# A change to a kernel

A Trainium2 kernel in raw Bass. Each change is traced through the code before it is run; then its result is given, and at the end why.

## The inputs

The reference program's inputs, by name, type and shape:

~~~text
L0_attn_a_x: float32 [4, 512, 256]
L0_attn_a_log_decay: float32 [16]
L0_attn_a_Wq: float32 [256, 256]
L0_attn_a_Wk: float32 [256, 256]
L0_attn_a_Wv: float32 [256, 256]
L0_attn_a_Wo: float32 [256, 256]
L0_attn_a_Wg1: float32 [256, 16]
L0_attn_a_Wg2: float32 [16, 256]
L0_attn_a_norm_w: float32 [256]
L0_attn_b_Wq: float32 [256, 256]
L0_attn_b_Wk: float32 [256, 64]
L0_attn_b_Wv: float32 [256, 64]
L0_attn_b_Wout: float32 [256, 256]
L0_ffn_gate_weight: float32 [32, 256]
L0_ffn_gate_up_proj: float32 [32, 192, 256]
L0_ffn_down_proj: float32 [32, 256, 96]
~~~

## The kernel

This version passes the check below. Parts that the changes do not touch are left out, as marked.

~~~python
from contextlib import ExitStack, contextmanager
import concourse.bass as bass
import numpy as np
from concourse import mybir
F32 = mybir.dt.float32
F32R = mybir.dt.float32r
I32 = mybir.dt.int32
U32 = mybir.dt.uint32
ALU = mybir.AluOpType
ACT = mybir.ActivationFunctionType
AX = mybir.AxisListType
P = 128
B, N, D = 4, 512, 256
TT = N // P
NT = B * TT
KD = D // P
H, HD = 16, 16
KV = 4
G = H // KV
PAD = 32
# ... lines 21 to 33 stand in the diff
AREA = 4 * TT * H * HD + TT * QKV + 3 * 4 * TT * KV * HD
PASSES = (("hi", "hi"), ("hi", "lo"), ("lo", "hi"))
@contextmanager
def signals(nc):
    given = []
    def sem(name):
        given.append(nc.alloc_semaphore(name))
        return given[-1]
    yield sem
    nc.clear_and_free_semaphores(given)
    nc.all_engine_barrier()
class Area:
    def __init__(self, nc, ctx, name, columns):
        ctx.enter_context(nc.sbuf_tensor(name, [P, columns], F32))
        self.nc, self.name, self.end = nc, name, nc.sbuf_base
        self.start = self.end - 4 * columns
class Placer:
    def __init__(self, area, use):
        self.area, self.use, self.at = area, use, area.start
# ... lines 53 to 58 left out
def loaded_parts(nc, ctx, name, shape):
    hi = ctx.enter_context(nc.sbuf_tensor(f"{name}_hi", shape, F32R))
    area = Area(nc, ctx, f"{name}_area", int(np.prod(shape[1:])))
    return Parts(hi, Placer(area, name).take("lo", shape, F32R)), Placer(area, name).take("raw", shape, F32)
class Steps:
    def __init__(self, eng, sem, base=0):
        self.eng, self.sem, self.base, self.n = eng, sem, base, 0
# ... lines 66 to 68 left out
    def settle(self):
        self.eng.wait_ge(self.sem, self.base + self.n)
class Parts:
    def __init__(self, hi, lo):
        self.hi, self.lo = hi, lo
# ... lines 74 to 76 left out
    pairs = [(s, m, sp, mp) for s, m in zip(stationary, moving) for sp, mp in PASSES]
    for i, (s, m, sp, mp) in enumerate(pairs):
        last = nc.tensor.matmul(out, s.hi if sp == "hi" else s.lo, m.hi if mp == "hi" else m.lo,
                                start=start and i == 0, stop=stop and i == len(pairs) - 1,
                                skip_group_check=True)
    return last
def lightning(nc, X, ident, ps, d, routing, xs_dram, tables_loaded, first_loads, x_loaded):
    HH = H // KD
    QUADS = H // 4
    UNITS = QUADS * TT
    HT2 = TT // 2
    W = HT2 * P
    STEPS_AHEAD = UNITS // 2
    DRAIN = 11
    FINAL = 2 * QUADS + 2
    BY_ACT = 40
    with ExitStack() as ctx:
        signal = ctx.enter_context(signals(nc))
        def sb(n, shape, dt=F32):
            return ctx.enter_context(nc.sbuf_tensor(f"a_{n}", shape, dt))
        def sem(n):
            return signal(f"a_{n}")
# ... lines 99 to 112 left out
        left = sb("left", [P, 1])
# ... lines 114 to 120 left out
        xn = sb("xn", [P, HT2, D])
        xt = parts("xt", [P, KD, W])
        q_t = sb("q_t", [P, KD, N])
        k_t = sb("k_t", [P, KD, N])
# ... lines 125 to 143 left out
        norm = Norm(nc, sb, signal, "a_ln", xn, HT2)
# ... lines 145 to 161 left out
        y_ready, y_added = sem("y_ready"), sem("y_added")
        bank_front, banks_route, bank_y, bank_turned = 0, [ps[:, 1, :]] * 4, 2, 3
# ... lines 164 to 170 left out
        block = ctx.enter_context(nc.Block())
# ... lines 172 to 175 left out
        def first(b):
            return isinstance(b, int) and b == 0
# ... lines 178 to 187 left out
        def scatters_at(unit):
            for f in range(B - 1):
                at = 2 * (unit - (f + 1) * UNITS - FINAL - routing.PLACED)
                if 0 <= at < routing.ALL:
                    yield f, at
                    yield f, at + 1
# ... lines 194 to 214 left out
        def _(sp):
            first_loads(sp, 0)
            sp.dma_start(ident[:, :], d["ident"]).then_inc(ident_loaded, 16)
            for _, raw, src in early:
                sp.dma_start(raw[:, :, :], src.rearrange("p (k n) -> p k n", k=KD)).then_inc(early_loaded, 16)
            for dst, src in consts:
                sp.dma_start(dst[:, :], src).then_inc(const_loaded, 16)
            for _, raw, src in late:
                sp.dma_start(raw[:, :, :], src.rearrange("p (k n) -> p k n", k=KD)).then_inc(late_loaded, 16)
            first_loads(sp, 1)
# ... lines 225 to 400 left out
            def finish(n, q, b):
                c = TT * b + n
                if q == 0 and exists(c - 1):
                    act.wait_ge(o_ready, c)
                    if some(c - 2):
                        act.wait_ge(o_turned, c - 2)
                    nc.scalar.copy(o_t[:, (n - 1) % 2, :], ps[:, bank_o, :]).then_inc(o_sb, 1)
                if q == 3 and exists(c - 2):
                    act.wait_ge(og_turned, c - 1)
                    if some(c - 2):
                        act.wait_ge(y_ready, c - 2)
                    nc.scalar.copy(og_t.hi[:, :, :],
                                   ps[:, bank_y, 0:D].rearrange("p (k n) -> p k n", k=KD)).then_inc(og_hi, 1)
# ... lines 414 to 468 left out
            def finish(n, q, b):
                c = TT * b + n
                if q in (0, 1) and exists(c - 2):
                    heads = slice(q * HH, (q + 1) * HH)
                    pool.wait_ge(ms_ready, c - 1)
                    if some(c - 2):
                        pool.wait_ge(scaled, c - 2)
                    nc.gpsimd.tensor_tensor(rrms[:, heads], ms[:, heads], root[:, heads],
                                            ALU.pow).then_inc(rrms_ready, 1)
                if q == 2 and exists(c - 1):
                    pool.wait_ge(og_ready, c)
                    if some(c - 1):
                        pool.wait_ge(ss_ready, c - 1)
                    nc.gpsimd.tensor_tensor(sq[:, :], og[:, (n - 1) % 2, :], og[:, (n - 1) % 2, :],
                                            ALU.mult).then_inc(sq_ready, 1)
# ... lines 484 to 645 left out
class Norm:
    def __init__(self, nc, take, signal, name, xn, tiles=TT):
        def sb(n, shape):
            return take(f"{name}_{n}", shape, F32)
        def sem(n):
            return signal(f"{name}_{n}")
        self.nc, self.xn, self.tiles = nc, xn, tiles
        self.steps = 2 * tiles + 1
# ... lines 654 to 694 left out
    def high(self, eng, f, k, xt, bank):
        eng.wait_ge(self.turned, KD * f + k + 1)
        self.nc.scalar.copy(xt.hi[:, k, :], bank[:, 0:self.tiles * P]).then_inc(self.hi_ready, 1)
    def low(self, eng, f, k, xt, bank):
        eng.wait_ge(self.hi_ready, KD * f + k + 1)
        self.nc.vector.tensor_tensor(xt.lo[:, k, :], bank[:, 0:self.tiles * P], xt.hi[:, k, :].bitcast(F32),
                                     ALU.subtract).then_inc(self.lo_ready, 1)
    def wait_low(self, eng, f, k):
        eng.wait_ge(self.lo_ready, KD * f + k + 1)
class Tables:
    def __init__(self, nc, sb):
        self.upper = sb("upper", [P, P])
        self.ones = sb("ones", [P, P])
        self.w_r = sb("w_r", [P, KD, E])
        self.pad_rows = sb("pad_rows", [P, ROW])
        self.iota = sb("iota", [P, 1])
        self.shift = sb("shift", [P, 1])
        self.dummy = sb("dummy_row", [P, 1])
        self.first = sb("first", [P, E])
        self.expert = sb("expert", [P, CLASSES * E])
        self.first_row = sb("first_row", [P, E])
# ... lines 716 to 721 stand in the diff
    RINGS = 2
    ALL = TT * TOPK
    def __init__(self, nc, take, signal, name, X, ident, tables, rows, xt, tab, pads, index):
        def sb(n, shape, dt=F32):
            return take(f"{name}_{n}", shape, dt)
        def sem(n):
            return signal(f"{name}_{n}")
        self.nc, self.X, self.ident, self.tables = nc, X, ident, tables
        self.rows, self.xt, self.tab, self.pads, self.index = rows, xt, tab, pads, index
# ... lines 731 to 746 left out
        self.ones8 = sb("ones8", [P, CLASSES * E])
        self.cum = sb("cum", [P, TT, TOPK])
# ... lines 749 to 754 left out
        self.rmass = sb("rmass", [P, TT])
        self.rest = sb("rest", [P, TT, E + TOPK])
        self.found = sb("found", [P, TT, E])
# ... lines 758 to 768 stand in the diff
        self.bound = sb("bound", [P, CLASSES, E])
# ... lines 770 to 779 left out
        self.row = sb("row", [P, 1])
# ... lines 781 to 788 left out
        self.scattered = [sem(f"scattered{f}") for f in range(B)]
# ... lines 790 to 801 left out
    def x_rows(self, f):
        return self.rows[:, f % self.RINGS, :, :]
# ... lines 804 to 808 left out
    def scatter(self, pool, f, k, xs):
        t, r = k // TOPK, k % TOPK
        if k == 0:
            pool.wait_ge(self.index_ready, f + 1)
        self.nc.gpsimd.indirect_dma_start(
            xs, bass.IndirectOffsetOnAxis(self.index[:, f, t, r:r + 1].bitcast(U32), 0),
            self.x_rows(f)[:, t, :], None, bounds_check=STORED - 1, oob_is_err=True).then_inc(self.scattered[f], 16)
    def tensor(self, pe, step, f, banks):
        nc, ps = self.nc, banks
# ... lines 818 to 854 left out
    def vector(self, dve, step, f, banks):
        nc, tables = self.nc, self.tables
        steps = Steps(dve, self.vec)
        steps.n = self.vec_n
        def each(v, n):
            return v[:, :, None].broadcast_to([P, TT, n])
# ... lines 861 to 896 left out
        if step == 8:
# ... lines 898 to 912 left out
            nc.vector.tensor_reduce(self.total[:, :], self.best[:, :, :], AX.X,
                                    ALU.add).then_inc(self.chosen_ready, 1)
        if step == 9:
# ... lines 916 to 919 left out
            steps.settle()
# ... lines 921 to 926 stand in the diff
            steps.settle()
            steps(nc.vector.tensor_scalar(self.active[:, :, 1:TOPK], self.cum[:, :, 0:TOPK - 1], KEEP, None,
# ... lines 929 to 934 stand in the diff
            steps(nc.vector.tensor_reduce(self.mass[:, :], self.kept[:, :, :], AX.X, ALU.add))
            steps(nc.vector.tensor_tensor(self.key[:, :, :], self.kept[:, :, :], self.inactive[:, :, :], ALU.add))
# ... lines 937 to 941 left out
            steps(nc.vector.reciprocal(self.rmass[:, :], self.mass_c[:, :]))
# ... lines 943 to 952 stand in the diff
                                  banks[3][:, TT * E:(TT + 2) * E].rearrange("p (c e) -> p c e", e=E)
# ... lines 954 to 958 left out
            nc.vector.tensor_scalar(self.index[:, f, :, :], self.placed8[:, :, :], -1.0, None,
                                    ALU.add).then_inc(self.index_ready, 1)
# ... lines 961 to 963 left out
        for n, (after, tiles) in enumerate(PHASES):
# ... lines 965 to 973 left out
    def count_tiles(self, dve, f):
        nc, tables = self.nc, self.tables
        steps = Steps(dve, self.lst)
        steps.n = self.lst_n
# ... lines 978 to 988 left out
    def list_tiles(self, dve, step, n, tiles):
        nc, tables = self.nc, self.tables
        steps = Steps(dve, self.lst)
        steps.n = self.lst_n
        final = n == len(PHASES) - 1
        Q = (1, 2, CLASSES)[n]
# ... lines 995 to 997 left out
        def each(v, q=Q):
            return v[:, None, :].broadcast_to([P, q, E])
# ... lines 1000 to 1022 left out
        if step == 14:
# ... lines 1024 to 1052 left out
            steps(nc.vector.tensor_copy(self.tab[:, n, 0:1], self.eid[:, :]))
            nc.vector.tensor_tensor(self.tab[:, n, 1:2], self.row[:, :], tables.dummy[:, :], ALU.add).then_inc(self.listed, 1)
# ... lines 1055 to 1077 stand in the diff
            self.nc.vector.tensor_tensor(parts[:, 0:left, :], parts[:, 0:left, :], parts[:, left:2 * left, :],
# ... lines 1079 to 1094 stand in the diff
            return ctx.enter_context(nc.sbuf_tensor(f"{name}_{n}", shape, dt))
        def sem(n):
            return signal(f"{name}_{n}")
        xs = sb("xs", [P, RING, 2, ROW])
        xts = sb("xts", [P, 2, 2 * KD * P])
# ... lines 1100 to 1122 stand in the diff
                routing.wait_tiles(eng, n)
            return nc.values_load(routing.tab[at:at + 1, n, 0:1], engines=[engine], min_val=0, max_val=E - 1,
                                  skip_runtime_bounds_check_because="the tile list is clipped to the experts")
        @block.sync
        def _(sp):
            def load(i):
                u, j = i // 2, i % 2
                n, at = place(i)
                if at == 0:
                    routing.wait_tiles(sp, n)
                    for f in range(PHASES[n][0] + 1):
                        sp.wait_ge(routing.scattered[f], 16 * routing.ALL)
                    if n == LAST:
                        sp.wait_ge(pads_stored, 16 * E)
                if j == 0 and u >= RING:
                    sp.wait_ge(y_ready, u - RING + 1)
                row = nc.values_load(routing.tab[at:at + 1, n, 1:2], engines=[mybir.EngineType.SP], min_val=0,
# ... lines 1140 to 1151 stand in the diff
                for e in range(first, first + count):
                    row = nc.values_load(routing.pads[0:1, e:e + 1], engines=[mybir.EngineType.SP], min_val=0,
                                         max_val=DUMMY - P,
# ... lines 1155 to 1170 stand in the diff
                pe.wait_ge(loaded[u % RING], 32 * (u // RING + 1))
                if u >= 2:
# ... lines 1173 to 1179 left out
            def gate_up(u):
                experts_of = [expert_of(pe, mybir.EngineType.PE, 2 * u + j) for j in range(2)]
# ... lines 1182 to 1248 left out
        def _(dve):
            def gated(u):
# ... lines 1251 to 1256 left out
                nc.vector.tensor_tensor(h[:, u % 2, :, 0:INTER], up, gate[:, u % 2, :, :],
                                        ALU.mult).then_inc(h_ready, 1)
            def weigh(u):
# ... lines 1260 to 1274 stand in the diff
                    gated(u - 1)
# ... lines 1276 to 1282 stand in the diff
                for step, f in steps_at(u):
# ... lines 1284 to 1294 stand in the diff
    UNITS = KV * GROUP
    ROT = D + KV * HD
    HEADS = H + KV
    LAG = 2
    RING = LAG + 1
    LATE = 6
    with ExitStack() as ctx:
        signal = ctx.enter_context(signals(nc))
        def sb(n, shape, dt=F32):
            return ctx.enter_context(nc.sbuf_tensor(f"b_{n}", shape, dt))
        def sem(n):
            return signal(f"b_{n}")
# ... lines 1307 to 1311 left out
        ahead = Placer(area, "b")
        xt = Parts(sb("xt_hi", [P, KD, N], F32R), sb("xt_lo", [P, KD, N], F32R))
# ... lines 1314 to 1337 stand in the diff
        q_hi, k_hi, q_stacked, k_stacked = sem("q_hi"), sem("k_hi"), sem("q_stacked"), sem("k_stacked")
        q_turned, k_turned, q_parts, k_parts = sem("q_turned"), sem("k_turned"), sem("q_parts"), sem("k_parts")
# ... lines 1340 to 1344 left out
        y_ready, y_added = sem("y_ready"), sem("y_added")
        w_loaded, w_hi_done, w_lo_done = sem("w_loaded"), sem("w_hi_done"), sem("w_lo_done")
        VEC = norm.steps + 6 * TT
        FINISH = 10
        bank_values, bank_out = 6, 7
# ... lines 1350 to 1357 stand in the diff
                  (sin[:, :, :].rearrange("p t n -> p (t n)"), d["sin"])]
# ... lines 1359 to 1364 left out
        def first(b):
            return isinstance(b, int) and b == 0
        def last(b):
# ... lines 1368 to 1376 left out
        def steps_at(slot, b):
# ... lines 1378 to 1382 left out
        def slots_of(spans, slot):
            at = 0
            for begin, end, each in spans:
                if begin <= slot < end:
                    return range(at + (slot - begin) * each, at + (slot - begin + 1) * each)
                at += (end - begin) * each
            return range(0)
        def scatters_at(slot, b):
            if b == B - 2:
                for k in slots_of(((2, 10, 1), (17, 29, 2)), slot):
                    yield 0, k
            if last(b):
                for k in slots_of(((0, 10, 1), (12, 23, 2)), slot):
# ... lines 1396 to 1413 stand in the diff
            for b in range(B):
                body(b, b < B - 1)
        @block.sync
        def _(sp):
# ... lines 1418 to 1423 stand in the diff
            load_down(sp)
        @block.tensor
        def _(pe):
            def prepare(slot, f):
                if slot == 6:
                    if not first(f):
                        pe.wait_ge(q_parts, PAIRS * f)
                        pe.wait_ge(k_parts, PAIRS * f)
                    for k in range(KD):
                        norm.turn(pe, f, k, ident, ps[:, 4 + k, :])
                if 9 <= slot < 9 + TT:
                    t = slot - 9
                    if t == 0:
                        norm.wait_low(pe, f, KD - 1)
# ... lines 1438 to 1525 left out
            def finish(slot, b):
                if slot == 3:
                    turn_values(KV - 1, b)
                if slot == 4:
                    turn_heads(0, b)
                if slot == (5 if last(b) else 7):
                    turn_heads(1, b)
                if slot == 6:
                    project(0, b)
                if slot == 9:
                    project(1, b)
# ... lines 1537 to 1567 left out
        def _(act):
# ... lines 1569 to 1589 left out
            def q_out(f, i):
                act.wait_ge(q_turned, PAIRS * f + i + 1)
                nc.scalar.copy(q_t[:, i, :], ps[:, turn_bank(f, i), :]).then_inc(q_parts, 1)
            def finish(slot, b):
                if slot in (5, 8):
                    y = 0 if slot == 5 else 1
                    act.wait_ge(heads_turned, 2 * b + y + 1)
                    if y == 1:
                        act.wait_ge(y_ready, 2 * b + 1)
                    nc.scalar.copy(heads_t.hi[:, :, :],
                                   heads_bank(y, b).rearrange("p (k n) -> p k n", k=KD)).then_inc(heads_hi, 1)
            def body(b, more):
                for u in range(UNITS):
# ... lines 1603 to 1605 left out
                        q_out(b, LATE + u // 2 - 1)
# ... lines 1607 to 1612 stand in the diff
                        last_use = (UNITS - 1 - u) // RING * RING + u
                        act.wait_ge(values_done, UNITS * (b - 1) + last_use + 1)
                    nc.scalar.activation(probs[:, u % RING, :, :], ps[:, 2 * (u % 2):2 * (u % 2) + 2, :], ACT.Exp,
                                         scale=float(HD) ** -0.5).then_inc(exp_done, 1)
# ... lines 1617 to 1630 left out
        def _(pool):
            def prepare(slot, f):
                if slot == 1 and not first(f):
                    norm.invert(pool, f)
                if 11 <= slot < 11 + TT:
                    t = slot - 11
                    pool.wait_ge(qkv_sb, TT * f + t + 1)
                    nc.gpsimd.tensor_tensor(squares[:, t, :], raw[:, t, 0:ROT], raw[:, t, 0:ROT],
                                            ALU.mult).then_inc(squares_done, 1)
# ... lines 1640 to 1643 left out
            def body(b, more):
                for u in range(UNITS):
                    if more:
# ... lines 1647 to 1654 stand in the diff
            routing.exponent(pool)
# ... lines 1656 to 1660 left out
            nc.gpsimd.memset(v_pad[:, :, :, HD:HD + 1], 1.0).then_inc(zeroed, 1)
# ... lines 1662 to 1669 stand in the diff
            half = HD // 2
            def rotate(t, f, steps):
                def table(v, o, n):
                    return v[:, t, None, o:o + n].broadcast_to([P, HEADS, n])
                rows, cos_term, sin_term = (v[:, t, 0:ROT].rearrange("p (h e) -> p h e", e=HD)
# ... lines 1675 to 1686 left out
            def prepare(slot, f, done):
# ... lines 1688 to 1694 stand in the diff
                        dve.wait_ge(q_turned, PAIRS * f)
                    norm.scale(dve, f, x_of(f))
# ... lines 1697 to 1707 left out
                if slot == 15:
                    steps.settle()
                    nc.vector.tensor_scalar(mean_sq[:, 0, :], ssq[:, 0, :], 1.0 / D, 1e-6, ALU.mult, ALU.add)
                    nc.vector.tensor_scalar(mean_sq[:, 1, :], ssq[:, 1, :], 1.0 / (KV * HD), 1e-6, ALU.mult,
                                            ALU.add).then_inc(mean_ready, 1)
# ... lines 1713 to 1778 left out
            def body(b, more):
                done = 0
                for u in range(UNITS):
# ... lines 1782 to 1793 left out
                    for step, f in steps_at(u, b):
                        if step == 0:
# ... lines 1796 to 1807 stand in the diff
                if slot == 5:
# ... lines 1809 to 1813 left out
                                    ALU.subtract).then_inc(w_lo_done, 1)
# ... lines 1815 to 1839 stand in the diff
    with ExitStack() as ctx:
        signal = ctx.enter_context(signals(nc))
        def sb(n, shape, dt=F32):
            return ctx.enter_context(nc.sbuf_tensor(n, shape, dt))
        X = sb("X", [P, NT, D])
        ident = sb("ident", [P, P])
        ps = ctx.enter_context(nc.psum_tensor("ps", [P, 8, N], F32))
        w_gu = sb("w_gu", [P, KD, WIDE])
        area = Area(nc, ctx, "area", AREA)
        w_d = {use: Placer(area, use).take("w_d", [P, E * D], F32) for use in ("f", "g")}
        tables = Tables(nc, sb)
        rows = sb("route_rows", [P, Routing.RINGS, TT, ROW])
# ... lines 1852 to 1870 stand in the diff
        def first_loads(sp, part):
            if part == 0:
                sp.dma_start(X[:, 0:TT, :], x_rows[:, 0:TT, :]).then_inc(x_loaded[0], 16)
                return
            sp.dma_start(X[:, TT:NT, :], x_rows[:, TT:NT, :]).then_inc(x_loaded[1], 16)
            for dst, src in loads:
                sp.dma_start(dst, src).then_inc(tables_loaded, 16)
# ... lines 1878 to 1886 stand in the diff
        def steps_at(u):
            if u < Routing.STEPS:
                yield u, B - 1
        def scatters_at(u, scattered):
            left = (Routing.ALL - scattered) // 2
            if u < left:
                yield B - 2, scattered + 2 * u
                yield B - 2, scattered + 2 * u + 1
            at = 2 * (u - Routing.PLACED)
# ... lines 1896 to 1934 stand in the diff
    out = np.zeros((w.shape[0], n), w.dtype)
    out[:, :w.shape[1]] = w
    return out
def constants():
# ... lines 1939 to 1952 left out
    c["part"] = np.broadcast_to((P * j + 1).astype(f), (P, NT)).copy()
    c["dummy"] = (DUMMY + P * np.maximum(i - 2 * E, 0)).astype(f)[:, None].copy()
# ... lines 1955 to 1962 stand in the diff
    angle = np.arange(N, dtype=f)[:, None] * (f(1.0) / scale)[None, :]
    sin, cos = np.sin(angle), np.cos(angle)
# ... lines 1965 to 1996 left out
~~~

## The check

Each version is built for the chip and then run in the instruction-level simulator with its race detector on. The run must end, and the outputs must be finite and agree with the reference within bounds. A version can fail by a data race, a semaphore race, a deadlock, NaN or inf, wrong values, a read of memory that it has not written, or a refusal by the build. The simulator fills memory that was never written with NaN and refuses most reads of bytes that still belong to an earlier tile.

## Change 1, to the kernel above

~~~diff
--- before.py
+++ after.py
@@ -21,13 +21,17 @@
 E, TOPK, KEEP = 32, 8, 0.8
 INTER = 96
 QKV = D + 2 * KV * HD
-ROW = D + E
+ROW = D + 2 * E
 ROOM = NT * P + P
 DUMMY = E * ROOM
+NOWHERE = 1 << 20
 CLASSES = 4
 COVERED = 96
 STORED = DUMMY + E * P
 PARTS_AT = 212960
+RESULTS = 16
+LATER = 11
+RESULTS_AT = PARTS_AT - RESULTS * 2 * D * 4
 TILES = NT * P * TOPK // P + E
 PHASES = ((1, 32), (2, 32), (3, TILES - 64))
 WIDE = E * 2 * INTER
@@ -716,6 +720,7 @@
         self.carry = sb("carry", [P, E])
         self.whole = sb("whole", [P, NT])
         self.part = sb("part", [P, NT])
+        self.slot = sb("slot", [P, TT])
 class Routing:
     STEPS = 15
     PLACED = 13
@@ -758,11 +763,12 @@
         self.others = self.shift
         self.chosen = sb("chosen", [P, TT, E])
         self.before = sb("before", [P, TT + 1, E])
-        self.place = sb("place", [P, TT, E])
-        self.placed8 = sb("placed8", [P, TT, TOPK])
+        self.place = self.found
+        self.placed8 = self.cum
         self.count = sb("count", [P, 2, E])
         self.real = sb("real", [P, 2, E])
         self.full = sb("full", [P, E, NT])
+        self.nth = self.full[:, 0:TT * E // NT, :].rearrange("p (t a) b -> p t (a b)", t=TT)
         self.covered = sb("covered", [P, CLASSES, E])
         self.whole = sb("whole", [P, E])
         self.begin = sb("begin", [P, CLASSES, E])
@@ -921,6 +927,10 @@
             steps(nc.vector.tensor_tensor(self.renorm[:, :, :], self.best[:, :, :], each(self.rtotal, TOPK),
                                           ALU.mult))
             steps.settle()
+            steps(nc.vector.tensor_tensor_scan(self.nth.rearrange("p t e -> p (t e)"),
+                                               self.ones8[:, 0:TT * E],
+                                               self.chosen[:, :, :].rearrange("p t e -> p (t e)"), 0.0, ALU.mult,
+                                               ALU.add))
             for t in range(TT):
                 steps(nc.vector.tensor_tensor_scan(self.cum[:, t, :], self.ones8[:, 0:TOPK], self.renorm[:, t, :],
                                                    0.0, ALU.mult, ALU.add))
@@ -929,6 +939,9 @@
                                           ALU.is_lt))
             steps.settle()
         if step == 10:
+            steps(nc.vector.scalar_tensor_tensor(out=self.x_rows(f)[:, :, D + E:ROW], in0=self.nth,
+                                                 scalar=float(f * TT * P * TOPK), in1=each(tables.slot, E),
+                                                 op0=ALU.add, op1=ALU.add))
             steps(nc.vector.tensor_tensor(self.kept[:, :, :], self.best[:, :, :], self.active[:, :, :], ALU.mult))
             steps(nc.vector.tensor_scalar(self.inactive[:, :, :], self.active[:, :, :], -1.0, None, ALU.add))
             steps.settle()
@@ -943,10 +956,11 @@
             steps(nc.vector.tensor_tensor(self.found[:, :, :], self.prob[:, :, 0:E], self.rest[:, :, 0:E],
                                           ALU.subtract))
             steps.settle()
-            steps(nc.vector.tensor_tensor(self.x_rows(f)[:, :, D:ROW], self.found[:, :, :], each(self.rmass, E),
+            steps(nc.vector.tensor_tensor(self.x_rows(f)[:, :, D:D + E], self.found[:, :, :], each(self.rmass, E),
                                           ALU.mult))
         if step == 12:
             dve.wait_ge(self.pos_ready, f + 1)
+            steps.settle()
             steps(nc.vector.tensor_tensor(self.place[:, :, :], banks[3][:, 0:TT * E].rearrange("p (t e) -> p t e", e=E),
                                           self.chosen[:, :, :], ALU.mult))
             nc.vector.tensor_copy(self.count[:, :, :],
@@ -1055,23 +1069,35 @@
         self.lst_n = steps.n
     def wait_tiles(self, eng, n):
         eng.wait_ge(self.listed, n + 1)
-class Gather:
+class Results:
     RING = 2
     FOLDS = TOPK.bit_length() - 1
-    def __init__(self, nc, sem, X, parts, index, ys_dram):
-        self.nc, self.X, self.parts, self.index, self.ys_dram = nc, X, parts, index, ys_dram
-        self.fetched = [sem(f"fetched{i}") for i in range(self.RING)]
+    def __init__(self, nc, sem, X, ys, slots, parts, y_dram):
+        self.nc, self.X, self.ys, self.slots, self.parts, self.y_dram = nc, X, ys, slots, parts, y_dram
+        self.scattered = [sem(f"scattered{i}") for i in range(RESULTS)]
+        self.loaded = [sem(f"loaded{i}") for i in range(self.RING)]
         self.folded, self.added = sem("folded"), sem("added")
-    def fetch(self, pool, k):
-        t, r = k // TOPK, k % TOPK
-        if r == 0 and t >= self.RING:
-            pool.wait_ge(self.added, t - self.RING + 1)
-        row = self.index[:, t // TT, t % TT, r:r + 1].bitcast(U32)
-        self.nc.gpsimd.indirect_dma_start(self.parts[:, t % self.RING, r, :], None, self.ys_dram,
-                                          bass.IndirectOffsetOnAxis(row, 0), bounds_check=STORED - 1,
-                                          oob_is_err=True).then_inc(self.fetched[t % self.RING], 16)
+    def at(self, u):
+        return (u - TILES // 2) % RESULTS
+    def wait_free(self, eng, u):
+        if u >= RESULTS:
+            eng.wait_ge(self.scattered[self.at(u)], 32 * (u // RESULTS))
+    def wait_scattered(self, eng, pairs):
+        for u in range(max(0, pairs - RESULTS), pairs):
+            eng.wait_ge(self.scattered[self.at(u)], 32 * (u // RESULTS + 1))
+    def scatter(self, pool, u):
+        i = self.at(u)
+        for j in range(2):
+            self.nc.gpsimd.indirect_dma_start(
+                self.y_dram, bass.IndirectOffsetOnAxis(self.slots[:, i, j:j + 1].bitcast(U32), 0), self.ys[:, i, j, :],
+                None, bounds_check=NT * P * TOPK - 1, oob_is_err=False).then_inc(self.scattered[i], 16)
+    def load(self, sp, t):
+        if t >= self.RING:
+            sp.wait_ge(self.added, t - self.RING + 1)
+        rows = self.y_dram[t * P * TOPK:(t + 1) * P * TOPK, :].rearrange("(p r) n -> p r n", r=TOPK)
+        sp.dma_start(self.parts[:, t % self.RING, :, :], rows).then_inc(self.loaded[t % self.RING], 16)
     def add(self, dve, t):
-        dve.wait_ge(self.fetched[t % self.RING], 16 * TOPK * (t // self.RING + 1))
+        dve.wait_ge(self.loaded[t % self.RING], 16 * (t // self.RING + 1))
         parts, left = self.parts[:, t % self.RING, :, :], TOPK
         for fold in range(self.FOLDS):
             left //= 2
@@ -1079,16 +1105,16 @@
                                          ALU.add).then_inc(self.folded, 1)
             dve.wait_ge(self.folded, self.FOLDS * t + fold + 1)
         self.nc.vector.tensor_tensor(self.X[:, t, :], self.X[:, t, :], parts[:, 0, :], ALU.add).then_inc(self.added, 1)
-def experts(nc, ident, ps, name, routing, w_gu, w_d, xs_dram, ys_dram, gather, steps_at, scatters_at, fetches_at,
-            adds_at, wait_weights):
+def experts(nc, ident, ps, name, routing, w_gu, w_d, xs_dram, results, steps_at, scatters_at, results_at, loads_at,
+            adds_at, out_rows, wait_weights):
     RING = 8
-    OUTS = 4
     PAIRS = TILES // 2
     LAST = len(PHASES) - 1
     GU = 2 * INTER
     FLUSH = 4
     PADS_AT = 20
     PADS = 4
+    LOADED = (COVERED // 2, COVERED // 2, COVERED // 2 + 16, PAIRS)
     with ExitStack() as ctx:
         signal = ctx.enter_context(signals(nc))
         def sb(n, shape, dt=F32):
@@ -1100,23 +1126,20 @@
         gate = sb("gate", [P, 2, 2, INTER])
         h = sb("h", [P, 2, 2, P])
         hts = sb("hts", [P, 2, 2 * P])
-        ys = sb("ys", [P, OUTS, 2, D])
         loaded = [sem(f"loaded{i}") for i in range(RING)]
         turned, xt_sb, gu_ready, silu_done = sem("turned"), sem("xt_sb"), sem("gu_ready"), sem("silu_done")
         h_zero, h_ready, h_turned, ht_sb = sem("h_zero"), sem("h_ready"), sem("h_turned"), sem("ht_sb")
         down_ready, y_ready, pads_stored = sem("down_ready"), sem("y_ready"), sem("pads_stored")
-        y_stored = [sem(f"y_stored{i}") for i in range(OUTS)]
+        out_stored = sem("out_stored")
         bank_x, bank_gu, bank_h, bank_y = (0, 2), (3, 4), 5, (6, 7)
         bank_route = [ps[:, 1, :]] * 4
         starts = [sum(tiles for _, tiles in PHASES[:n]) for n in range(len(PHASES))]
-        assert nc.sbuf_base <= PARTS_AT
+        print(name, nc.sbuf_base, RESULTS_AT)
+        assert nc.sbuf_base <= RESULTS_AT
         block = ctx.enter_context(nc.Block())
         def place(i):
             n = max(n for n, start in enumerate(starts) if start <= i)
             return n, i - starts[n]
-        def wait_stored(eng, pairs):
-            for i in range(OUTS):
-                eng.wait_ge(y_stored[i], 32 * len(range(i, pairs, OUTS)))
         def expert_of(eng, engine, i):
             n, at = place(i)
             if at == 0:
@@ -1140,12 +1163,6 @@
                                      max_val=STORED - P,
                                      skip_runtime_bounds_check_because="the tile list is clipped to the rows")
                 sp.dma_start(xs[:, u % RING, j, :], xs_dram[bass.ds(row, P), :]).then_inc(loaded[u % RING], 16)
-                return row
-            def store(u, rows):
-                sp.wait_ge(y_ready, u + 1)
-                for j in range(2):
-                    sp.dma_start(ys_dram[bass.ds(rows[j], P), :],
-                                 ys[:, u % OUTS, j, :]).then_inc(y_stored[u % OUTS], 16)
             def store_pads(first, count):
                 if first == 0:
                     routing.wait_tiles(sp, LAST)
@@ -1155,16 +1172,28 @@
                                          skip_runtime_bounds_check_because="an expert has at most every token")
                     sp.dma_start(xs_dram[bass.ds(row, P), :],
                                  routing.tables.pad_rows[:, :]).then_inc(pads_stored, 16)
-            held = {}
+            def load_results(t):
+                if t % TT == 0:
+                    results.wait_scattered(sp, LOADED[t // TT])
+                results.load(sp, t)
+                if out_rows is not None and t >= results.RING:
+                    store(t - results.RING)
+            def store(t):
+                sp.wait_ge(results.added, t + 1)
+                sp.dma_start(out_rows[:, t, :], results.X[:, t, :]).then_inc(out_stored, 16)
             wait_weights(sp)
-            for u in range(PAIRS + RING):
+            for u in range(PAIRS + 3 * TT):
                 if u < PAIRS:
-                    held[u] = [load(2 * u), load(2 * u + 1)]
-                if u >= RING:
-                    store(u - RING, held.pop(u - RING))
+                    load(2 * u)
+                    load(2 * u + 1)
                 if PADS_AT <= u < PADS_AT + E // PADS:
                     store_pads(PADS * (u - PADS_AT), PADS)
-            wait_stored(sp, PAIRS)
+                for t in loads_at(u):
+                    load_results(t)
+            if out_rows is not None:
+                for t in range(NT - results.RING, NT):
+                    store(t)
+                sp.wait_ge(out_stored, 16 * NT)
         @block.tensor
         def _(pe):
             def turn(u):
@@ -1260,15 +1289,17 @@
                 experts_of = [expert_of(dve, mybir.EngineType.DVE, 2 * u + j) for j in range(2)]
                 dve.wait_ge(loaded[u % RING], 32 * (u // RING + 1))
                 dve.wait_ge(down_ready, u + 1)
-                if u >= OUTS:
-                    dve.wait_ge(y_stored[u % OUTS], 32 * (u // OUTS))
+                results.wait_free(dve, u)
+                i = results.at(u)
+                for j in range(2):
+                    nc.vector.tensor_copy(results.slots[:, i, j:j + 1], xs[:, u % RING, j, bass.ds(experts_of[j] + D + E, 1)])
                 for j in range(2):
                     share = xs[:, u % RING, j, bass.ds(experts_of[j] + D, 1)]
-                    ins = nc.vector.tensor_scalar(ys[:, u % OUTS, j, :], ps[:, bank_y[u % 2], j * D:(j + 1) * D], share,
+                    ins = nc.vector.tensor_scalar(results.ys[:, i, j, :], ps[:, bank_y[u % 2], j * D:(j + 1) * D], share,
                                                   None, ALU.mult)
                 ins.then_inc(y_ready, 1)
             nc.vector.memset(h[:, :, :, INTER:], 0.0).then_inc(h_zero, 1)
-            for u in range(PAIRS + FLUSH):
+            for u in range(PAIRS + 3 * TT):
                 if 0 <= u - 4 < PAIRS:
                     weigh(u - 4)
                 if 0 <= u - 1 < PAIRS:
@@ -1276,7 +1307,7 @@
                 for step, f in steps_at(u):
                     routing.vector(dve, step, f, bank_route)
                 for t in adds_at(u):
-                    gather.add(dve, t)
+                    results.add(dve, t)
         @block.gpsimd
         def _(pool):
             for u in range(PAIRS + FLUSH):
@@ -1284,11 +1315,12 @@
                     routing.gpsimd(pool, step, f)
                 for f, k in scatters_at(u):
                     routing.scatter(pool, f, k, xs_dram)
-                for k in fetches_at(u):
-                    if k == 0:
-                        wait_stored(pool, COVERED // 2)
-                    gather.fetch(pool, k)
-def attention(nc, X, ident, ps, d, area, routing, xs_dram, gather, load_down):
+                for v in results_at(u):
+                    pool.wait_ge(y_ready, v + 1)
+                    results.scatter(pool, v)
+            if out_rows is None:
+                results.wait_scattered(pool, PAIRS - LATER)
+def attention(nc, X, ident, ps, d, area, routing, xs_dram, results, load_down):
     PAIRS = H // 2
     SRC = 4 * HD
     GROUP = TT * 2
@@ -1314,24 +1346,28 @@
         work = ahead.take("work", [P, TT * H * SRC], F32)
         raw = ahead.take("raw", [P, TT, QKV], F32)
         k_stack = ahead.take("k_stack", [P, TT * KV, 3 * SRC], F32)
-        q_t = sb("q_t", [P, PAIRS, N], F32R)
-        k_t = sb("k_t", [P, 2 * KV, N], F32R)
         v_pad = sb("v_pad", [P, TT, KV, PAD])
         ssq = sb("ssq", [P, 2, TT])
         mean_sq = sb("mean_sq", [P, 2, TT])
         rrms = sb("rrms", [P, 2, TT])
         root = sb("root", [P, 2, TT])
+        xn = work[:, 0:TT * D].rearrange("p (t n) -> p t n", t=TT)
+        norm = Norm(nc, sb, signal, "ln", xn)
+        q_t = sb("q_t", [P, PAIRS, N], F32R)
+        k_t = sb("k_t", [P, 2 * KV, N], F32R)
+        print("kt end", nc.sbuf_base, RESULTS_AT + (RESULTS - LATER) * 2 * D * 4)
+        assert nc.sbuf_base <= RESULTS_AT + (RESULTS - LATER) * 2 * D * 4
         probs = sb("probs", [P, RING, 2, N])
         enc = sb("enc", [P, N])
         rsum = sb("rsum", [P, TT, G])
         heads = sb("heads", [P, TT, D])
         heads_t = Parts(sb("heads_t_hi", [P, KD, 2 * P], F32R), sb("heads_t_lo", [P, KD, 2 * P], F32R))
-        xn = work[:, 0:TT * D].rearrange("p (t n) -> p t n", t=TT)
+        assert nc.sbuf_base <= PARTS_AT
+        print("attn end", nc.sbuf_base)
         term1 = work[:, 0:TT * ROT].rearrange("p (t n) -> p t n", t=TT)
         term2 = work[:, TT * ROT:2 * TT * ROT].rearrange("p (t n) -> p t n", t=TT)
         squares = work[:, 2 * TT * ROT:3 * TT * ROT].rearrange("p (t n) -> p t n", t=TT)
         q_stack = work[:, :].rearrange("p (r c) -> p r c", c=SRC)
-        norm = Norm(nc, sb, signal, "ln", xn)
         vec, const_loaded, zeroed, root_set = sem("vec"), sem("const_loaded"), sem("zeroed"), sem("root_set")
         qkv_ready, qkv_sb, squares_done = sem("qkv_ready"), sem("qkv_sb"), sem("squares_done")
         mean_ready, rrms_ready, rotated = sem("mean_ready"), sem("rrms_ready"), sem("rotated")
@@ -1350,8 +1386,7 @@
         banks_route = [ps[:, 4, :], ps[:, 5, :], ps[:, 4, :], ps[:, 7, :]]
         ROUTE = {10: 0, 11: 1, 12: 2, 16: 4, 17: 5, 18: 6, 20: 7, 22: 8, 24: 9, 26: 10, 29: 11, 30: 12, 31: 13}
         ROUTE_LAST = {10: 0, 11: 1, 12: 2, 13: 4, 14: 5, 15: 6, 16: 7, 17: 8, 18: 9, 19: 10, 21: 11, 22: 12, 23: 13, 24: 14}
-        FETCHES = TT * TOPK
-        FETCH_FIRST = 2 * FETCHES + 2 * TOPK
+        LATE_PAIRS = range(TILES // 2 - LATER, TILES // 2)
         block = ctx.enter_context(nc.Block())
         consts = [(w_out_raw[:, :, :].rearrange("p k n -> p (k n)"), d["Wout"]),
                   (cos[:, :, :].rearrange("p t n -> p (t n)"), d["cos"]),
@@ -1396,18 +1431,12 @@
                     yield 1, k
                 for k in slots_of(((23, UNITS, 2),), slot):
                     yield 2, k
-        def fetches_at(slot, b):
+        def results_at(slot, b):
             if b < 0:
-                for k in slots_of(((17, 25, 2),), slot):
-                    yield 2 * FETCHES + k
-            if b == 0:
-                for k in slots_of(((2, 10, 1), (17, 25, 1)), slot):
-                    yield FETCH_FIRST + k
-            if b == 1:
-                for k in slots_of(((2, 10, 1), (17, 29, 2)), slot):
-                    yield 3 * FETCHES + k
+                for i in slots_of(((2, 5, 1), (17, 21, 2)), slot):
+                    yield LATE_PAIRS[i]
         def adds_at(slot, b):
-            sums = {-1: {3: 7}, 0: {1: 8, 3: 9, 13: 10, 28: 11}, 1: {13: 12, 23: 13, 27: 14, 31: 15}}
+            sums = {-1: {6: 4, 10: 5, 26: 6, 30: 7}, 0: {1: 8, 3: 9, 13: 10, 28: 11}, 1: {13: 12, 23: 13, 27: 14, 31: 15}}
             if b in sums and slot in sums[b]:
                 yield sums[b][slot]
         def batches(body):
@@ -1418,6 +1447,10 @@
             sp.dma_start(w_qkv_raw[:, :], d["WqkvB"]).then_inc(w_loaded, 16)
             for dst, src in consts:
                 sp.dma_start(dst, src).then_inc(const_loaded, 16)
+            for t in range(TT, NT):
+                if t == 3 * TT:
+                    results.wait_scattered(sp, TILES // 2)
+                results.load(sp, t)
             sp.wait_ge(q_turned, PAIRS * B)
             sp.wait_ge(k_turned, PAIRS * B)
             sp.wait_ge(v_copied, KV * B)
@@ -1607,6 +1640,8 @@
                     if more:
                         prepare(u, b + 1)
                     act.wait_ge(logits_ready, UNITS * b + u + 1)
+                    if u == 0 and first(b):
+                        results.wait_scattered(act, TILES // 2)
                     if u >= RING:
                         act.wait_ge(values_done, UNITS * b + u - RING + 1)
                     elif not first(b):
@@ -1647,8 +1682,8 @@
                         prepare(u, b + 1)
                     for step, f in steps_at(u, b):
                         routing.gpsimd(pool, step, f)
-                    for k in fetches_at(u, b):
-                        gather.fetch(pool, k)
+                    for v in results_at(u, b):
+                        results.scatter(pool, v)
                     for f, k in scatters_at(u, b):
                         routing.scatter(pool, f, k, xs_dram)
             norm.exponent(pool)
@@ -1662,8 +1697,8 @@
             pool.wait_ge(root_set, 1)
             for slot in range(UNITS):
                 prepare(slot, 0)
-                for k in fetches_at(slot, -1):
-                    gather.fetch(pool, k)
+                for v in results_at(slot, -1):
+                    results.scatter(pool, v)
             batches(body)
         @block.vector
         def _(dve):
@@ -1688,7 +1723,7 @@
                 steps = Steps(dve, vec, f * VEC)
                 steps.n = done
                 if slot == 0:
-                    dve.wait_ge(gather.added, TT * (f + 1))
+                    dve.wait_ge(results.added, TT * (f + 1))
                     norm.statistics(dve, steps, f, x_of(f))
                 if slot == 5:
                     if not first(f):
@@ -1796,12 +1831,12 @@
                             dve.wait_ge(y_added, 2 * (f + 1))
                         routing.vector(dve, step, f, banks_route)
                     for t in adds_at(u, b):
-                        gather.add(dve, t)
+                        results.add(dve, t)
             done = 0
             routing.set_constants()
             for slot in range(UNITS):
                 for t in adds_at(slot, -1):
-                    gather.add(dve, t)
+                    results.add(dve, t)
                 if slot == 23:
                     dve.wait_ge(zeroed, 3)
                 done = prepare(slot, 0, done)
@@ -1815,25 +1850,6 @@
             batches(body)
             for slot in range(FINISH):
                 finish(slot, B - 1)
-def finish(nc, X, gather, fetched, added, out_rows):
-    with ExitStack() as ctx:
-        signal = ctx.enter_context(signals(nc))
-        out_stored = signal("o_out_stored")
-        block = ctx.enter_context(nc.Block())
-        @block.sync
-        def _(sp):
-            for t in range(NT):
-                sp.wait_ge(gather.added, t + 1)
-                sp.dma_start(out_rows[:, t, :], X[:, t, :]).then_inc(out_stored, 16)
-            sp.wait_ge(out_stored, 16 * NT)
-        @block.gpsimd
-        def _(pool):
-            for k in range(fetched, NT * TOPK):
-                gather.fetch(pool, k)
-        @block.vector
-        def _(dve):
-            for t in range(added, NT):
-                gather.add(dve, t)
 def program(nc, d, out):
     x_rows = d["x"].rearrange("b (t p) n -> p (b t) n", p=P)
     out_rows = out.rearrange("b (t p) n -> p (b t) n", p=P)
@@ -1852,19 +1868,21 @@
         route_xt = sb("route_xt", [P, KD, N])
         tab = sb("tab", [P, len(PHASES), 2], I32)
         pads = sb("pads", [P, E], I32)
-        index = {use: sb(f"index_{use}", [P, B, TT, TOPK], I32) for use in ("f", "g")}
+        index = sb("index", [P, B, TT, TOPK], I32)
         xs_dram = nc.dram_tensor("expert_rows", (STORED, ROW), F32, kind="Internal").ap()
-        ys_dram = nc.dram_tensor("result_rows", (STORED, D), F32, kind="Internal").ap()
-        parts = nc.alloc_sbuf_tensor_at("parts", [P, Gather.RING, TOPK, D], F32, offset=PARTS_AT)
+        y_dram = nc.dram_tensor("result_rows", (NT * P * TOPK, D), F32, kind="Internal").ap()
+        slots = sb("result_slots", [P, RESULTS, 2], I32)
+        ys = nc.alloc_sbuf_tensor_at("ys", [P, RESULTS, 2, D], F32, offset=RESULTS_AT)
+        parts = nc.alloc_sbuf_tensor_at("parts", [P, Results.RING, TOPK, D], F32, offset=PARTS_AT)
         x_loaded = [signal(f"x_loaded{i}") for i in range(2)]
         tables_loaded, pad_loaded = signal("tables_loaded"), signal("pad_loaded")
-        gu_loaded, dummy_stored, ys_cleared = signal("gu_loaded"), signal("dummy_stored"), signal("ys_cleared")
+        gu_loaded, dummy_stored = signal("gu_loaded"), signal("dummy_stored")
         down_loaded = {use: signal(f"down_loaded_{use}") for use in ("f", "g")}
         loads = [(tables.upper[:, :], d["upper"]), (tables.w_r[:, :, :].rearrange("p k n -> p (k n)"), d["Wr"]),
                  (tables.iota[:, :], d["iota"]), (tables.first_row[:, :], d["first_row"]),
                  (tables.carry[:, :], d["carry"]), (tables.whole[:, :], d["whole"]), (tables.part[:, :], d["part"]),
                  (tables.shift[:, :], d["shift"]), (tables.dummy[:, :], d["dummy"]), (tables.first[:, :], d["first"]),
-                 (tables.expert[:, :], d["expert"]), (tables.ones[:, :], d["all_ones"])]
+                 (tables.expert[:, :], d["expert"]), (tables.ones[:, :], d["all_ones"]), (tables.slot[:, :], d["slot"])]
         Routing.TABLES = len(loads)
         def load_down(sp, use):
             sp.dma_start(w_d[use][:, :], d["Wdown"]).then_inc(down_loaded[use], 16)
@@ -1878,9 +1896,6 @@
             sp.dma_start(tables.pad_rows[:, :], d["pad_rows"]).then_inc(pad_loaded, 16)
             sp.dma_start(w_gu[:, :, :], d["Wgu"].rearrange("p (k n) -> p k n", k=KD)).then_inc(gu_loaded, 16)
             load_down(sp, "f")
-            for e in range(E):
-                rows = STORED // E
-                sp.dma_start(ys_dram[e * rows:(e + 1) * rows, :], d["zeros"]).then_inc(ys_cleared, 16)
             sp.wait_ge(pad_loaded, 16)
             sp.dma_start(xs_dram[DUMMY:STORED, :].rearrange("(b p) n -> p b n", p=P),
                          tables.pad_rows[:, None, :].broadcast_to([P, E, ROW])).then_inc(dummy_stored, 16)
@@ -1896,39 +1911,45 @@
             if left <= u and 0 <= at < Routing.ALL:
                 yield B - 1, at
                 yield B - 1, at + 1
-        def fetches_at(u):
-            at = 2 * (u - COVERED // 2 - 4)
-            if 0 <= at < 2 * Routing.ALL:
-                yield at
-                yield at + 1
-        def adds_at(u):
-            at = u - COVERED // 2 - 10
-            if at >= 0 and at % 4 == 0:
-                yield at // 4
+        def results_at(u, scattered, last):
+            busy = Routing.PLACED + Routing.ALL // 2
+            pairs = TILES // 2 if last else TILES // 2 - LATER
+            left = (Routing.ALL - scattered) // 2
+            if left <= u < Routing.PLACED:
+                yield u - left
+            if u == busy:
+                for v in range(max(0, Routing.PLACED - left), pairs):
+                    yield v
+        def sums_at(u, last):
+            first, count = (70, NT) if last else (74, TT)
+            at = u - first
+            if at >= 0 and at % 2 == 0 and at // 2 < count:
+                yield at // 2
         def weights_ready(use):
             def wait(eng):
                 eng.wait_ge(gu_loaded, 16)
                 eng.wait_ge(down_loaded[use], 16)
                 eng.wait_ge(dummy_stored, 16)
-                eng.wait_ge(ys_cleared, 16 * E)
             return wait
         for use in ("f", "g"):
             with signals(nc) as of_routing, ExitStack() as held:
                 def take(n, shape, dt=F32):
                     return held.enter_context(nc.sbuf_tensor(n, shape, dt))
                 routing = Routing(nc, take, of_routing, f"{use}_route", X, ident, tables, rows, route_xt, tab, pads,
-                                  index[use])
-                gather = Gather(nc, lambda n: signal(f"{use}_{n}"), X, parts, index[use], ys_dram)
+                                  index)
+                results = Results(nc, lambda n: signal(f"{use}_result_{n}"), X, ys, slots, parts, y_dram)
                 if use == "f":
                     lightning(nc, X, ident, ps, d, routing, xs_dram, tables_loaded, first_loads, x_loaded)
                     scattered = 8
                 else:
-                    attention(nc, X, ident, ps, d, area, routing, xs_dram, folding, lambda sp: load_down(sp, "g"))
+                    attention(nc, X, ident, ps, d, area, routing, xs_dram, held_results, lambda sp: load_down(sp, "g"))
                     scattered = 18
-                experts(nc, ident, ps, use, routing, w_gu, w_d[use], xs_dram, ys_dram, gather, steps_at,
-                        lambda u: scatters_at(u, scattered), fetches_at, adds_at, weights_ready(use))
-                folding = gather
-        finish(nc, X, gather, 2 * TT * TOPK, 2 * TT - 1, out_rows)
+                final = use == "g"
+                experts(nc, ident, ps, use, routing, w_gu, w_d[use], xs_dram, results, steps_at,
+                        lambda u: scatters_at(u, scattered), lambda u: results_at(u, scattered, final),
+                        lambda u: sums_at(u, final), lambda u: sums_at(u, final), out_rows if final else None,
+                        weights_ready(use))
+                held_results = results
 def halves(w):
     return np.ascontiguousarray(w.reshape(KD, P, -1).transpose(1, 0, 2).reshape(P, -1))
 def columns(w, n):
@@ -1955,8 +1976,10 @@
     c["shift"] = (P * i).astype(f)[:, None] - c["dummy"]
     c["first"] = c["first_row"] - f(1)
     c["expert"] = np.broadcast_to(np.tile(np.arange(E), CLASSES).astype(f), (P, CLASSES * E)).copy()
-    c["zeros"] = np.zeros((STORED // E, D), f)
     c["pad_rows"] = np.zeros((P, ROW), f)
+    c["pad_rows"][:, D + E:] = NOWHERE
+    t = np.arange(TT)
+    c["slot"] = (TOPK * (t[None, :] * P + i[:, None]) - TOPK * t[None, :] - 1).astype(f)
     c["head_rows"] = (i[:, None] // HD == np.arange(P // HD)[None, :]).astype(f)
     c["diagonal"] = np.repeat(c["head_rows"], PAD, axis=1)
     scale = f(10000.0) ** (np.arange(0, HD, 2, dtype=f) / f(HD))
~~~

### Trace

1. Hunks in order.
- Constants: `ROW` becomes D + 2E = 320; `NOWHERE`, `RESULTS = 16`, `LATER = 11`, `RESULTS_AT` are added.
- `Tables.slot` is added. In `Routing`, `place` aliases `found`, `placed8` aliases `cum`, and `nth` aliases part of `full`.
- Step 9 adds a scan into `nth`; step 10 writes slot numbers to `x_rows` columns D+E:ROW, and its last write narrows; step 12 gains a `settle`.
- `Gather` becomes `Results`: `scattered[16]`, `loaded[2]`, `folded`, `added`.
- `experts`: `ys`, `y_stored` and `store(u, rows)` go; SP gains `load_results` and `store(t)`; `weigh` copies slot numbers; SP and vector loops run `PAIRS + 3 * TT`; pool scatters results.
- `attention`: allocations are reordered, with late scatters, loads on SP, and a wait before `probs`.
- `finish` goes. `program` gains `y_dram`, `slots`, `ys`, `results_at` and `sums_at`; the zero fill goes.
- `constants` gains `slot` and pad columns of `NOWHERE`.

2. Sizes. B = 4, TT = 4, NT = 16, TOPK = 8, E = 32. `TILES` = 128 + 32 = 160, so `PAIRS` = 80. `RESULTS_AT` = 212960 - 16·2·256·4 = 180192, and `ys` ends at 212960, where `parts` starts. `parts` takes 2·8·256·4 = 16384 bytes and ends at 229344, under the 229376 bytes per partition that the Trainium skill's SBUF page gives. The totals behind `assert nc.sbuf_base <= RESULTS_AT` cannot be formed from the printed lines.

3. Slot numbers. `nth` takes 8 of the 32 rows of `full`, which is 128 elements; the scan over `chosen` gives 8t + rank with rank 1 to 8. `slot` is 8(128t + i) - 8t - 1. The sum plus `f * 4096` is 4096f + 8(128t + i) + rank - 1, which is the row that `load` reads as `(p r)`. For f = 3, t = 3, i = 127, rank 8 it is 16383, the last row of `y_dram`. Pad rows give 1048576, above `NT * P * TOPK - 1`, and `oob_is_err=False` skips them. The values are exact in fp32. Other uses of `full` are in left-out lines, so their order is not settled here.

4. Are all `y_dram` rows written before they are read? `LOADED` is 48, 48, 64, 80 pairs. Batches 0 and 1 hold at most 64 full tiles plus 32 partial ones, 96 tiles or 48 pairs; batch 2 brings it to 128 tiles, or 64 pairs. This rests on class order in `list_tiles`, which is left out, but the counts agree with `COVERED = 96`.

5. The results ring. `at(u)` = (u - 80) % 16 = u % 16. For u = 16, `wait_free` waits for `scattered[0]` to reach 32, after both DMAs of pair 0. For u = 79 it waits for `scattered[15]` at 128. Could pair u + 16's increments meet an earlier wait on the same semaphore? Its scatter follows `y_ready`, which follows `wait_free` at the full count, so each count comes from finished pairs alone. The slot copies sit before the instruction that increments `y_ready` on the same vector queue, and pool waits for it.

6. Pool in `experts`. For "g", `scattered` = 18, so `left` = 7. u = 7..12 yields v = 0..5, and u = 29 yields v = 6..79. At u = 7 it needs `y_ready` 1, from `weigh(0)` at vector trip 4. Vector first waits on pair 6's scatter in `weigh(22)`, at trip 26, after its routing steps at 0..14; pool's routing scatters at 13..28 are not behind it. For "f", `left` = 12: v = 0 at u = 12, then 1..68 at u = 29. No cycle appears.

7. The carry-over into attention. Late pairs 69..79 use slots 5..15. Pool ends "f" with `wait_scattered(pool, 69)`, which covers slots 0..4 at 160 and slots 5..15 at 128. `k_t` must end by slot 5's start, and ACT waits for all 80 before its first `probs` write. `slots_of(((2, 5, 1), (17, 21, 2)), slot)` gives 3 + 8 = 11 indices, matching `LATER`. SP loads t = 4..15, waiting for 80 pairs before t = 12; vector adds 4..7, 8..11 and 12..15 in turn. With t = 0..3 in `experts`, the "f" layer reaches 16 adds.

8. The "f" sums in `experts`. `first, count` = 74, 4: trips 74, 76, 78 and 80 yield t = 0..3, within `range(80 + 12)`. Load t = 2 at trip 78 waits for `added` 1 from trip 74. Closed.

9. The "g" sums. `first, count = (70, NT)`, so t comes at u = 70 + 2t:

| t | trip u |
|---|---|
| 0 | 70 |
| 5 | 80 |
| 10 | 90 |
| 11 | 92 |
| 15 | 100 |

Both the SP and vector loops say `for u in range(PAIRS + 3 * TT)`, which is 0..91. Do trips 92 to 100 exist anywhere else? SP's and vector's sums both come only from `sums_at(u, final)` inside these loops, and `finish`, which used to complete the remaining fetches and adds, is removed. Tiles 11..15 are therefore neither loaded nor added.

10. What waits on them. In the loop SP loads t = 0..10 and stores t - 2, tiles 0..8. After it, `for t in range(NT - results.RING, NT): store(t)` runs t = 14 and 15. `store(14)` does `sp.wait_ge(results.added, 15)`. `added` is incremented once per `results.add`, and vector issues 11 of them, so it stops at 11. No other printed line increments the "g" `added`: attention uses `held_results`, the "f" object with its own semaphores.

11. Could the count be met otherwise? The final wait `16 * NT` = 256 on `out_stored` is also out of reach: 9 stores in the loop plus 2 after it give 11 · 16 = 176. Two independent counts miss the same five trips, and `TT` = 4 and `NT` = 16 are fixed by the printed `B, N, D = 4, 512, 256`.

12. Weighing. Scatter ring, row numbers and the carry-over into attention close on the printed lines. Unseen uses of `full`, the unseen `x_rows` waits and unformed space totals leave smaller risks of a race or a refusal. The stall at `store(14)` is certain on every schedule: SP should wait for `added` 15 with no instruction left to raise it past 11. The forecast is a hang at the end of the second expert layer.

Verdict before the run: it deadlocks (chance of passing: 3 in 100).

### Result

The version deadlocked.

~~~text
DeadlockException: Deadlock detected!
simulate(): machine quiescent with 5 timeline(s) still parked — deadlock:
  Core 0: SP is stuck at I-20462 (DMACopy, kernel.py:1183): g_result_added (Sem168) is 11 and must be >= 15. Everything found on this core that adds to it has run; DVE I-29589 (TensorTensor, kernel.py:1107) is the last in program order.
  Core 0: DVE is stuck at I-30303 (EventSemaphore, just after kernel.py:1107): barrier_Pool_Activation_PE_DVE_SP_release (Sem97) is 0 and must be >= 1. PL I-30308 (EventSemaphore, just before kernel.py:47) would add 4, but comes 1 instruction after I-30307, where PL is stuck; 3 more instructions would add to it.
  Core 0: PL is stuck at I-30307 (EventSemaphore, just before kernel.py:47): barrier_Pool_Activation_PE_DVE_SP_gather (Sem96) is 3 and must be >= 4. SP I-30304 (Drain, just after kernel.py:1183) would add 1, but comes 3 instructions after I-20462, where SP is stuck; 12 more instructions would add to it.
  Core 0: ACT is stuck at I-30299 (EventSemaphore, just after kernel.py:1267): barrier_Pool_Activation_PE_DVE_SP_release (Sem97) is 0 and must be >= 1. PL I-30308 (EventSemaphore, just before kernel.py:47) would add 4, but comes 1 instruction after I-30307, where PL is stuck; 3 more instructions would add to it.
  Core 0: PE is stuck at I-30301 (EventSemaphore, just after kernel.py:1234): barrier_Pool_Activation_PE_DVE_SP_release (Sem97) is 0 and must be >= 1. PL I-30308 (EventSemaphore, just before kernel.py:47) would add 4, but comes 1 instruction after I-30307, where PL is stuck; 3 more instructions would add to it.
~~~

## Trying a fix

Steps 9 and 10 found it: SP's DMACopy at kernel.py:1183 is `store(14)`, needing `g_result_added` 15 where DVE's 11 adds are spent. `range(PAIRS + 3 * TT)` is short; both loops must reach trip 100. Extending them keeps the spacing in `sums_at`. The other parked engines only await the closing barrier.

~~~diff
--- before.py
+++ after.py
@@ -1183,5 +1183,5 @@
                 sp.dma_start(out_rows[:, t, :], results.X[:, t, :]).then_inc(out_stored, 16)
             wait_weights(sp)
-            for u in range(PAIRS + 3 * TT):
+            for u in range(PAIRS + 6 * TT):
                 if u < PAIRS:
                     load(2 * u)
@@ -1300,5 +1300,5 @@
                 ins.then_inc(y_ready, 1)
             nc.vector.memset(h[:, :, :, INTER:], 0.0).then_inc(h_zero, 1)
-            for u in range(PAIRS + 3 * TT):
+            for u in range(PAIRS + 6 * TT):
                 if 0 <= u - 4 < PAIRS:
                     weigh(u - 4)
~~~

Both loops now cover trips 0 to 103, so tiles 11 to 15 are loaded and added. `added` reaches 16, and 14 stores in the loop plus 2 after it bring `out_stored` to 256. Tile 12 waits for all 80 pairs, already scattered independently of these trips. The first layer gains only empty trips, and no space is used. The remaining risk is wrong values or a race that the stall hid; a pass is likely. Chance of passing: 88 in 100.

The patched version passed the check.

The pass confirms that `added` and `out_stored` reach their final counts and that the stall hid no other fault the check reports; the patched version was not run on a chip. The patch cures the fault and adds no line that waits. It keeps the whole change: in the second layer the added trips carry the five missing sums, and in the first layer they yield none. Neither hunk was run alone, so the need for each rests on the counts.

## Why change 1 failed

The rule is in the code: a wait whose count no instruction is left to supply stalls on every schedule. Before the change, `finish` took up whatever the loops had not reached, with `for k in range(fetched, NT * TOPK)` and `for t in range(added, NT)`. A chip would hang as well; the Trainium skill's page on debugging hangs names unsatisfiable semaphore waits as a cause.

The trace in hindsight. The forecast of a deadlock was right, and steps 9 and 10 decided it. Step 11's second count also holds: 176 of 256 is five stores short, those of tiles 9 to 13.

Steps 2, 3 and 4 left the SBUF totals, other uses of `full` and the class order in `list_tiles` open, since those lines are left out. The patched version keeps that code and passes, so the check finds no fault there.

To carry over. When a change moves a drain stage into an existing loop and deletes the block that used to finish it, compute the last trip at which the schedule function yields and compare it with the trip count of every engine's loop that consumes it.
